# A change to a kernel

A Trainium2 kernel in Tile. Each change is traced through the code before it is run; then its result is given, and at the end why.

## The inputs

From the reference program:

~~~python
kernel_name = 'mk_adj_preln_d1_adj_256_f98fdc'
def setup_inputs(seed: int = 0):
    np.random.seed(seed)
    _w = jnp.asarray
    def _rec_inputs():
        import jax
        import jax.numpy as jnp
        _gk = jax.random.key(seed)
        x = -0.0005207 + 1.001 * jax.random.normal(jax.random.fold_in(_gk, 1), (3327, 256), jnp.float32)
        _a = jax.random.bernoulli(jax.random.fold_in(_gk, 2), 0.00120228, (3327, 3327))
        _a = jnp.logical_or(_a, jnp.eye(3327, dtype=bool))
        _af = _a.astype(jnp.float32)
        _af = _af * jax.random.uniform(jax.random.fold_in(_gk, 3), (3327, 3327), jnp.float32, 0.05, 1)
        adj = _af
        return x, adj
    x, adj = _rec_inputs()
    def _L0_gnn_setup():
        import jax, jax.numpy as jnp
        import numpy as np
        D_IN = 256
        D_ATTN = 64
        STEPS = 2
        TOP_P = 0.9
        TAU = 1.0
        LN_EPS = 1e-05
        N_NODES = 8192
        def _top_p_attention(X, W1, W2, W3):
            q = X @ W1.T @ W2.T
            k = X @ W3.T
            logits = q @ k.T / TAU
            probs = jax.nn.softmax(logits, axis=-1)
            idx = jnp.argsort(-probs, axis=-1)
            sp = jnp.take_along_axis(probs, idx, axis=-1)
            cs = jnp.cumsum(sp, axis=-1)
            keep_sorted = cs - sp < TOP_P
            rows = jnp.arange(probs.shape[0])[:, None]
            mask = jnp.zeros(probs.shape, dtype=bool).at[rows, idx].set(keep_sorted)
            A = probs * mask
            return A / jnp.maximum(A.sum(-1, keepdims=True), 1e-12)
        key = jax.random.key(seed)
        ks = jax.random.split(key, 8)
        N, d, da, steps = (N_NODES, D_IN, D_ATTN, STEPS)
        X = jax.random.normal(ks[0], (N, d), dtype=jnp.float32)
        S = jax.random.uniform(ks[1], (N, N), dtype=jnp.float32)
        W1 = jax.random.normal(ks[2], (da, d), dtype=jnp.float32) / np.sqrt(d)
        W2 = jax.random.normal(ks[3], (da, da), dtype=jnp.float32) / np.sqrt(da)
        W3 = jax.random.normal(ks[4], (da, d), dtype=jnp.float32) / np.sqrt(d)
        U1 = jax.random.normal(ks[5], (steps, d, d), dtype=jnp.float32) / np.sqrt(d)
        U2 = jax.random.normal(ks[6], (steps, d, d), dtype=jnp.float32) / np.sqrt(d)
        ln_g = jnp.ones((d,), dtype=jnp.float32)
        ln_b = jnp.zeros((d,), dtype=jnp.float32)
        return {'X': X, 'S': S, 'W1': W1, 'W2': W2, 'W3': W3, 'U1': U1, 'U2': U2, 'ln_g': ln_g, 'ln_b': ln_b}
    _L0_gnn_all = _L0_gnn_setup()
    _L0_gnn_in = {k: v for k, v in _L0_gnn_all.items() if k in ('W1', 'W2', 'W3', 'U1', 'U2', 'ln_g', 'ln_b', )}
    del _L0_gnn_all
    return {
        "x": x,
        "adj": adj,
        "L0_gnn_W1": _L0_gnn_in["W1"],
        "L0_gnn_W2": _L0_gnn_in["W2"],
        "L0_gnn_W3": _L0_gnn_in["W3"],
        "L0_gnn_U1": _L0_gnn_in["U1"],
        "L0_gnn_U2": _L0_gnn_in["U2"],
        "L0_gnn_ln_g": _L0_gnn_in["ln_g"],
        "L0_gnn_ln_b": _L0_gnn_in["ln_b"],
    }
~~~

## The kernel

This version passes the check below. Parts that the changes do not touch are left out, as marked.

~~~python
import math
from contextlib import ExitStack
import concourse.bass as bass
import concourse.tile as tile
from concourse import mybir
from concourse.masks import make_identity
from concourse._compat import with_exitstack
F32 = mybir.dt.float32
I32 = mybir.dt.int32
I16 = mybir.dt.int16
U8 = mybir.dt.uint8
AF = mybir.ActivationFunctionType
ALU = mybir.AluOpType
AX = mybir.AxisListType
PSUM = bass.MemoryType.PSUM
P = 128
N = 3327
D = 256
DA = 64
NT = (N + P - 1) // P
NP = NT * P
ND = D // P
TOP_P = 0.9
LN_EPS = 1e-5
SCALE = 1.9
BITS = 27
FIRST = 2.0 ** -7
# ... lines 28 to 42 left out
):
    nc = tc.nc
    const = ctx.enter_context(tc.tile_pool(name="const", bufs=1))
    nodes = ctx.enter_context(tc.tile_pool(name="nodes", bufs=1))
    epool = ctx.enter_context(tc.tile_pool(name="e", bufs=4))
    scan = ctx.enter_context(tc.tile_pool(name="scan", bufs=1))
    adjp = ctx.enter_context(tc.tile_pool(name="adjp", bufs=2))
    tpool = ctx.enter_context(tc.tile_pool(name="tpool", bufs=2))
    row = ctx.enter_context(tc.tile_pool(name="row", bufs=2))
    small = ctx.enter_context(tc.tile_pool(name="small", bufs=4))
    ps_l = ctx.enter_context(tc.tile_pool(name="ps_l", bufs=2, space=PSUM))
    ps_t = ctx.enter_context(tc.tile_pool(name="ps_t", bufs=2, space=PSUM))
    ps_a = ctx.enter_context(tc.tile_pool(name="ps_a", bufs=1, space=PSUM))
    ps_r = ctx.enter_context(tc.tile_pool(name="ps_r", bufs=1, space=PSUM))
    ps_m = ctx.enter_context(tc.tile_pool(name="ps_m", bufs=2, space=PSUM))
    x0 = nodes.tile([P, NT, D + 1], F32, tag="x0", name="x0")
    xf1 = nodes.tile([P, NT, D], F32, tag="xf1", name="xf1")
    xa1 = nodes.tile([P, NT, D + 1], F32, tag="xa1", name="xa1")
    kT = nodes.tile([DA, NP], F32, tag="kT", name="kT")
    rrs = nodes.tile([P, NT], F32, tag="rrs", name="rrs")
# ... lines 63 to 67 left out
    ident = const.tile([P, P], F32, tag="ident", name="ident")
    make_identity(nc, ident)
    w1 = const.tile([P, ND, DA], F32, tag="w1", name="w1")
    w3 = const.tile([P, ND, DA], F32, tag="w3", name="w3")
    w2 = const.tile([DA, DA], F32, tag="w2", name="w2")
# ... lines 73 to 75 left out
    u1 = const.tile([P, 2, ND, D], F32, tag="u1", name="u1")
    u2 = const.tile([P, 2, ND, D], F32, tag="u2", name="u2")
    gam = const.tile([P, D], F32, tag="gam", name="gam")
    bet = const.tile([P, D], F32, tag="bet", name="bet")
# ... lines 80 to 86 left out
    mhalf = const.tile([P, 1], F32, tag="mhalf", name="mhalf")
    nc.gpsimd.memset(mhalf, -0.5)
    def mean_rstd(rows):
        st = small.tile([P, 6], F32, tag="bn", name="st")
        mv = small.tile([P, 2], F32, tag="mv", name="mv")
        rstd = small.tile([P, 1], F32, tag="rstd", name="rstd")
        nc.vector.bn_stats(st, rows)
        nc.vector.bn_aggr(mv, st)
        nc.gpsimd.tensor_scalar(rstd, mv[:, 1:2], LN_EPS, None, ALU.add)
        nc.gpsimd.tensor_tensor(rstd, rstd, mhalf, ALU.pow)
        return mv[:, 0:1], rstd
    def transposed(rows):
        pt = ps_t.tile([P, 4, P], F32, tag="pt", name="pt")
        for c in range(ND):
            nc.tensor.transpose(pt[:, c, :], rows[:, c * P : (c + 1) * P], ident)
        xT = row.tile([P, ND, P], F32, tag="xT", name="xT", bufs=4)
        nc.scalar.copy(xT, pt[:, :ND, :])
        return xT
    def weights(xa, t, z):
        xT = transposed(xa[:, t, :D])
        pq = ps_m.tile([P, D], F32, tag="pm", name="pq")
        for c in range(ND):
            nc.tensor.matmul(pq[:DA, :P], w1[:, c, :], xT[:, c, :], start=c == 0, stop=c == ND - 1)
        q1 = row.tile([DA, P], F32, tag="q1", name="q1")
        nc.scalar.copy(q1, pq[:DA, :P])
        pq2 = ps_m.tile([P, D], F32, tag="pm", name="pq2")
        nc.tensor.matmul(pq2[:DA, :P], w2, q1, start=True, stop=True)
        qT = row.tile([DA, P], F32, tag="qT", name="qT")
        nc.scalar.copy(qT, pq2[:DA, :P])
        e = epool.tile([P, NP], F32, tag="e", name="e")
        for j in range(0, NP, 512):
            w = min(512, NP - j)
            pl = ps_l.tile([P, 512], F32, tag="pl", name="pl")
            nc.tensor.matmul(pl[:, :w], qT, kT[:, j : j + w], start=True, stop=True)
            nc.scalar.copy(e[:, j : j + w], pl[:, :w])
        bias = small.tile([P, 1], F32, tag="bias", name="bias")
        nc.vector.tensor_reduce(bias, e[:, :N], AX.X, ALU.max, negate=True)
        nc.vector.tensor_scalar(bias, bias, math.log(SCALE), None, ALU.add)
        nc.scalar.activation(e[:, :N], e[:, :N], AF.Exp, bias=bias, accum_out=z)
        nc.gpsimd.memset(e[:, N:NP], 0.0)
        return e
    def nucleus(es, z):
        n = len(es)
        thr = small.tile([P, 2], F32, tag="thr", name="thr")
        cand = small.tile([P, 2], F32, tag="cand", name="cand")
        ncand = small.tile([P, 2], F32, tag="ncand", name="ncand")
        over = small.tile([P, 2], F32, tag="over", name="over")
        cnt = small.tile([P, 2], F32, tag="cnt", name="cnt")
        mass = small.tile([P, 2], F32, tag="mass", name="mass")
        low = small.tile([P, 2], I32, tag="low", name="low")
# ... lines 137 to 139 left out
        for k in range(BITS - 1, -1, -1):
            nc.vector.tensor_scalar(ncand, cand, -1.0, None, ALU.mult)
            for a in range(n):
                ja = scan.tile([P, NP], U8, tag="ja", name="ja")
                nc.scalar.activation(ja, es[a], AF.Relu, bias=ncand[:, a : a + 1],
                                     accum_out=over[:, a : a + 1])
                jv = scan.tile([P, NP], U8, tag="jv", name="jv")
# ... lines 147 to 154 left out
        rc = small.tile([P, 2], F32, tag="rc", name="rc")
        nc.vector.reciprocal(rc, cand)
        nc.vector.tensor_scalar(ncand, cand, -1.0, None, ALU.mult)
        lim = small.tile([P, 2], F32, tag="lim", name="lim")
        for a in range(n):
# ... lines 160 to 163 left out
            eq = scan.tile([P, NP], U8, tag="jv", name="eq")
            nc.vector.tensor_scalar(eq, e, cand[:, c], None, ALU.is_equal)
            nth = scan.tile([P, NP], I16, tag="nth", name="nth")
# ... lines 167 to 173 left out
    def attend(e, xa, dst):
        pa = ps_a.tile([P, D + 1], F32, tag="pa", name="pa")
        for j0 in range(0, NT, 4):
            w = min(4, NT - j0)
            pt = ps_t.tile([P, 4, P], F32, tag="pt", name="pt")
            for j in range(w):
                nc.tensor.transpose(pt[:, j, :], e[:, (j0 + j) * P : (j0 + j + 1) * P], ident)
            eT = tpool.tile([P, 4, P], F32, tag="eT", name="eT", bufs=3)
            nc.scalar.copy(eT[:, :w, :], pt[:, :w, :])
            for j in range(w):
                nc.tensor.matmul(pa, eT[:, j, :], xa[:, j0 + j, :],
                                 start=j0 + j == 0, stop=j0 + j == NT - 1)
        ra = small.tile([P, 1], F32, tag="ra", name="ra")
        nc.vector.reciprocal(ra, pa[:, D : D + 1])
        nc.scalar.mul(dst, pa[:, :D], ra)
    def diffuse(xf, t, w, dst):
        pr = ps_r.tile([P, D + 1], F32, tag="pr", name="pr")
        half = NT // 2
        for h in range(2):
            at = adjp.tile([P, half, P], F32, tag="at", name="at")
            nc.sync.dma_start(at, adj[t, :, h * half : (h + 1) * half, :])
            for j in range(half):
                jj = h * half + j
                nc.tensor.matmul(pr[:, :w], at[:, j, :], xf[:, jj, :w],
                                 start=jj == 0, stop=jj == NT - 1)
        if w > D:
            rs = small.tile([P, 1], F32, tag="rs", name="rs")
            nc.vector.tensor_scalar(rs, pr[:, D : D + 1], 1.0, None, ALU.add)
            nc.vector.reciprocal(rrs[:, t : t + 1], rs)
        nc.vector.tensor_tensor(dst, pr[:, :D], xf[:, t, :D], ALU.add)
        nc.gpsimd.tensor_scalar(dst, dst, rrs[:, t : t + 1], None, ALU.mult)
# ... lines 205 to 208 left out
    def finish(t, xf2, xa2):
        parts = (
            (transposed(xf1[:, t, :]), u1, 0),
            (transposed(xa1[:, t, :D]), u2, 0),
            (transposed(xf2), u1, 1),
            (transposed(xa2), u2, 1),
        )
        pz = ps_m.tile([P, D], F32, tag="pm", name="pz")
        for i, (xT, u, n) in enumerate(parts):
            for c in range(ND):
                nc.tensor.matmul(pz, xT[:, c, :], u[:, n, c, :],
                                 start=i == 0 and c == 0, stop=i == 3 and c == ND - 1)
        y = row.tile([P, D], F32, tag="y", name="y")
        nc.vector.tensor_tensor(y, pz, x0[:, t, :D], ALU.add)
        xr = row.tile([P, D], F32, tag="xr", name="xr")
        nc.sync.dma_start(xr, x[t * P : (t + 1) * P])
        nc.gpsimd.tensor_tensor(xr, xr, bet, ALU.add)
        mean, rstd = mean_rstd(y)
        nc.vector.tensor_scalar(y, y, mean, rstd, ALU.subtract, ALU.mult)
        nc.gpsimd.tensor_tensor(y, y, gam, ALU.mult)
        nc.gpsimd.tensor_tensor(y, y, xr, ALU.add)
        h = min(P, N - t * P)
        nc.sync.dma_start(out[t * P : t * P + h], y[:h])
    groups = [tuple(range(t, min(NT, t + 2))) for t in range(0, NT, 2)]
    for step in range(2):
        xa = (x0, xa1)[step]
        xf = (x0, xf1)[step]
        for t in range(NT):
            xT = transposed(xa[:, t, :D])
            pk = ps_m.tile([P, D], F32, tag="pm", name="pk")
# ... lines 239 to 242 left out
        def start(g):
            z = small.tile([P, 2], F32, tag="z", name="z")
            return z, [weights(xa, t, z[:, i : i + 1]) for i, t in enumerate(groups[g])]
        ready = start(0)
        for g, ts in enumerate(groups):
# ... lines 248 to 251 left out
            for t in ts:
                if step == 0:
                    diffuse(xf, t, D + 1, xf1[:, t, :])
                else:
                    xf2s.append(row.tile([P, D], F32, tag="xf2", name="xf2"))
                    diffuse(xf, t, D, xf2s[-1])
            nucleus(es, z)
            for i, t in enumerate(ts):
                if step == 0:
                    attend(es[i], xa, xa1[:, t, :D])
                else:
                    xa2 = row.tile([P, D], F32, tag="xa2", name="xa2")
                    attend(es[i], xa, xa2)
                    finish(t, xf2s[i], xa2)
BIG = 1.0e30
SEG = 168
NSEG = -(-NP // SEG)
ROUNDS = 6
TOPK = 8 * ROUNDS
PG = (5.74843733, -6.98979285, 0.99704953, 5.43935628, -3.98711357)
PK = (3.57528079, -2.54929187, 0.86603878)
YLO, YHI = 0.003, 0.72
HALF = NT // 2
AD = 5
@with_exitstack
def guess_graph_layer(ctx, tc, x, adj, w1t, w2t, w3t, u1t, u2t, ln_g, ln_b, out, flag):
    nc = tc.nc
    const = ctx.enter_context(tc.tile_pool(name="const", bufs=1))
    nodes = ctx.enter_context(tc.tile_pool(name="nodes", bufs=1))
    epool = ctx.enter_context(tc.tile_pool(name="e", bufs=4))
    scan = ctx.enter_context(tc.tile_pool(name="scan", bufs=1))
    adjp = ctx.enter_context(tc.tile_pool(name="adjp", bufs=3))
    tpool = ctx.enter_context(tc.tile_pool(name="tpool", bufs=3))
    row = ctx.enter_context(tc.tile_pool(name="row", bufs=1))
    small = ctx.enter_context(tc.tile_pool(name="small", bufs=6))
    ps_l = ctx.enter_context(tc.tile_pool(name="ps_l", bufs=2, space=PSUM))
    ps_t = ctx.enter_context(tc.tile_pool(name="ps_t", bufs=2, space=PSUM))
    ps_a = ctx.enter_context(tc.tile_pool(name="ps_a", bufs=1, space=PSUM))
    ps_r = ctx.enter_context(tc.tile_pool(name="ps_r", bufs=1, space=PSUM))
    V, G, S, PE = nc.vector, nc.gpsimd, nc.scalar, nc.tensor
    x0 = nodes.tile([P, NT, D + 1], F32, tag="x0", name="x0")
    xf1 = nodes.tile([P, NT, D], F32, tag="xf1", name="xf1")
    xa1 = nodes.tile([P, NT, D + 1], F32, tag="xa1", name="xa1")
    keys = [nodes.tile([P, HALF, P], F32, tag=f"k{s}", name=f"k{s}") for s in range(2)]
    qry = nodes.tile([P, HALF, P], F32, tag="qry", name="qry")
    rrs = nodes.tile([P, NT], F32, tag="rrs", name="rrs")
# ... lines 298 to 301 left out
    ident = const.tile([P, P], F32, tag="ident", name="ident")
    make_identity(nc, ident)
    wk = const.tile([P, ND, 3 * DA], F32, tag="wk", name="wk")
# ... lines 305 to 308 left out
    w2d = const.tile([P, P], F32, tag="w2d", name="w2d")
# ... lines 310 to 312 left out
    u1 = const.tile([P, 2, ND, D], F32, tag="u1", name="u1")
    u2 = const.tile([P, 2, ND, D], F32, tag="u2", name="u2")
    gam = const.tile([P, D], F32, tag="gam", name="gam")
    bet = const.tile([P, D], F32, tag="bet", name="bet")
# ... lines 317 to 324 left out
    pwr = const.tile([P, 6], F32, tag="pwr", name="pwr")
    for k, c in enumerate((math.e, 1.0 / math.e, -0.5, 0.5, 0.25, -1.0)):
        G.memset(pwr[:, k : k + 1], c)
    ones = const.tile([P, 1], F32, tag="ones", name="ones")
    G.memset(ones, 1.0)
    fl = const.tile([P, 1], F32, tag="fl", name="fl")
    G.memset(fl, 0.0)
    gsum = const.tile([DA, 2, DA + 1], F32, tag="gsum", name="gsum")
    G.memset(gsum, 0.0)
    qm = const.tile([P, 2, 2 * DA + 1], F32, tag="qm", name="qm")
    bb = const.tile([P, TOPK + 1], F32, tag="bb", name="bb")
    G.memset(bb[:, 0:1], 0.0)
    pw = ps_t.tile([P, 4, P], F32, tag="pt", name="pw")
    PE.transpose(pw[:, 0, :], w2d, ident)
    w2x = const.tile([P, P], F32, tag="w2x", name="w2x")
    S.copy(w2x, pw[:, 0, :])
    def mean_rstd(rows):
        st = small.tile([P, 6], F32, tag="bn", name="st")
        mv = small.tile([P, 2], F32, tag="mv", name="mv")
        rstd = small.tile([P, 1], F32, tag="rstd", name="rstd")
        V.bn_stats(st, rows)
        V.bn_aggr(mv, st)
        G.tensor_scalar(rstd, mv[:, 1:2], LN_EPS, None, ALU.add)
        G.tensor_tensor(rstd, rstd, pwr[:, 2:3], ALU.pow)
        return mv[:, 0:1], rstd
    def transposed(rows):
        pt = ps_t.tile([P, 4, P], F32, tag="pt", name="pt")
        for c in range(ND):
            PE.transpose(pt[:, c, :], rows[:, c * P : (c + 1) * P], ident)
        xT = tpool.tile([P, ND, P], F32, tag="xT", name="xT", bufs=2)
        S.copy(xT, pt[:, :ND, :])
        return xT
    def prep(step, xa, t):
        h, j = divmod(t, HALF)
        xT = transposed(xa[:, t, :D])
        pk = ps_t.tile([P, 4, P], F32, tag="pt", name="pk")
        for c in range(ND):
            PE.matmul(pk[:, 0, :], wk[:, c, h * DA : h * DA + P], xT[:, c, :], start=c == 0, stop=c == ND - 1)
        for c in range(ND):
            PE.matmul(pk[:, 1, :DA], xT[:, c, :], wk[:, c, :DA], start=c == 0, stop=c == ND - 1)
        lo, hi = slice(0, DA), slice(DA, P)
        kp, qp = ((lo, hi), (hi, lo))[h]
        S.copy(keys[step][kp, j, :], pk[kp, 0, :])
        S.copy(qry[qp, j, :], pk[qp, 0, :])
        kr = small.tile([P, DA + 1], F32, tag="kr", name="kr", bufs=2)
        G.memset(kr[:, DA : DA + 1], 1.0)
        S.copy(kr[:, :DA], pk[:, 1, :DA])
        pg = ps_t.tile([P, 4, P], F32, tag="pt", name="pg")
        PE.matmul(pg[:DA, 0, : DA + 1], kr[:, :DA], kr, start=True, stop=True)
        V.tensor_tensor(gsum[:, step, :], gsum[:, step, :], pg[:DA, 0, : DA + 1], ALU.add)
    def moments(step):
        gs = small.tile([DA, DA + 1], F32, tag="gs", name="gs", bufs=1)
        V.tensor_scalar(gs, gsum[:, step, :], 1.0 / N, None, ALU.mult)
        pq = ps_t.tile([P, 4, P], F32, tag="pt", name="pq")
        PE.matmul(pq[:, 0, : DA + 1], w2x[:DA, :], gs, start=True, stop=True)
        V.tensor_copy(qm[:, step, :DA], w2d[:, :DA])
        V.tensor_copy(qm[:, step, DA:], pq[:, 0, : DA + 1])
    def weights(step, t):
        h, j = divmod(t, HALF)
        qp = slice(DA, P) if h == 0 else slice(0, DA)
        pq = ps_t.tile([P, 4, P], F32, tag="pt", name="pq")
        PE.matmul(pq[:, 0, :], w2d[qp, :], qry[qp, j, :], start=True, stop=True)
        PE.matmul(pq[:, 1:3, :].rearrange("p a b -> p (a b)")[:, : 2 * DA + 1], qry[qp, j, :],
                  qm[qp, step, :], start=True, stop=True)
        qT = tpool.tile([P, P], F32, tag="qT", name="qT", bufs=2)
        S.copy(qT, pq[:, 0, :])
        r = {}
        mq = small.tile([P, 2], F32, tag="mq", name="mq")
        qj = small.tile([P, DA], F32, tag="qj", name="qj", bufs=1)
        pr_ = pq[:, 1:3, :].rearrange("p a b -> p (a b)")
        V.tensor_copy(mq[:, 0:1], pr_[:, 2 * DA : 2 * DA + 1])
        qs = small.tile([P, DA], F32, tag="qs", name="qs", bufs=2)
        V.tensor_copy(qs, pr_[:, :DA])
        V.scalar_tensor_tensor(qj, qs, 1.0, pr_[:, DA : 2 * DA], ALU.mult, ALU.mult,
                               accum_out=mq[:, 1:2])
        e = epool.tile([P, NP], F32, tag="e", name="e")
        za = small.tile([P, 4], F32, tag="za", name="za")
        G.memset(e[:, N:NP], 0.0)
        w = HALF * P
        for n, c in enumerate(range(0, w, 512)):
            wd = min(512, w - c)
            pl = ps_l.tile([P, 2, 512], F32, tag="pl", name="pl")
# ... lines 407 to 414 left out
            else:
                zb = small.tile([P, 1], F32, tag="zb", name="zb")
                S.activation(e[:, c : c + wd], pl[:, 0, :wd], AF.Exp, accum_out=zb)
                S.activation(e[:, w + c : N], pl[:, 1, : wd - 1], AF.Exp, accum_out=za[:, n : n + 1])
                G.tensor_tensor(za[:, n : n + 1], za[:, n : n + 1], zb, ALU.add)
        g = small.tile([P, 24], F32, tag="g", name="g")
        col = lambda k: g[:, k : k + 1]
        m = mq[:, 0:1]
        G.tensor_tensor(g[:, 5:7], za[:, 0:2], za[:, 2:4], ALU.add)
        G.tensor_tensor(col(0), col(5), col(6), ALU.add)
        G.tensor_tensor(col(1), col(0), pwr[:, 5:6], ALU.pow)
        G.tensor_scalar(col(1), col(1), 10.0, None, ALU.mult)
        G.tensor_scalar(col(2), m, m, mq[:, 1:2], ALU.mult, ALU.subtract)
        G.tensor_scalar(col(2), col(2), -1.0e-6, None, ALU.min)
        G.tensor_scalar(col(3), col(2), -1.0, None, ALU.mult)
        G.tensor_tensor(col(3), col(3), pwr[:, 3:4], ALU.pow)
        G.tensor_scalar(col(5), col(2), -0.5, m, ALU.mult, ALU.add)
        G.tensor_tensor(col(5), pwr[:, 1:2], col(5), ALU.pow)
        G.tensor_scalar(col(5), col(5), col(0), 0.1 / N, ALU.mult, ALU.mult)
        G.tensor_scalar(col(5), col(5), YLO, YHI, ALU.max, ALU.min)
        G.tensor_tensor(col(4), col(5), pwr[:, 4:5], ALU.pow)
        y = col(4)
        G.tensor_scalar(col(6), y, PG[0], PG[1], ALU.mult, ALU.add)
        for a in PG[2:]:
            G.tensor_scalar(col(6), col(6), y, a, ALU.mult, ALU.add)
        G.tensor_scalar(col(8), col(6), col(3), m, ALU.mult, ALU.add)
        G.tensor_scalar(col(8), col(8), col(2), None, ALU.subtract)
        G.tensor_tensor(col(9), pwr[:, 0:1], col(8), ALU.pow)
        G.tensor_scalar(col(10), col(9), -1.0, None, ALU.mult)
# ... lines 444 to 446 left out
        r.update(e=e, g=g, col=col)
        return r
    def first(r):
        e, col = r["e"], r["col"]
        oa = small.tile([P, 2], F32, tag="oa", name="oa")
        ja = scan.tile([P, NP], U8, tag="ja", name="ja")
        S.activation(ja, e, AF.Relu, bias=col(10), accum_out=oa[:, 0:1])
        ja = scan.tile([P, NP], U8, tag="ja", name="ja")
        S.activation(ja, e, AF.Sign, bias=col(10), accum_out=oa[:, 1:2])
        G.tensor_scalar(col(5), oa[:, 1:2], 0.5, NP / 2.0, ALU.mult, ALU.add)
        G.tensor_scalar(col(5), col(5), col(9), oa[:, 0:1], ALU.mult, ALU.add)
        G.tensor_scalar(col(5), col(5), col(0), col(1), ALU.subtract, ALU.mult)
        G.tensor_scalar(col(12), col(5), -1.0, 0.1, ALU.mult, ALU.max)
        G.tensor_scalar(col(5), col(12), 10.0, None, ALU.min)
        G.tensor_tensor(col(5), col(5), col(11), ALU.pow)
        G.tensor_scalar(col(13), col(5), col(9), None, ALU.mult)
    def second(r):
        e, col = r["e"], r["col"]
        d1 = small.tile([P, 1], F32, tag="d1", name="d1")
        jv = scan.tile([P, NP], F32, tag="w", name="jv")
        V.scalar_tensor_tensor(jv, e, col(13), e, ALU.is_lt, ALU.mult, accum_out=d1)
        r1, c1 = col(14), col(13)
        G.tensor_scalar(r1, d1, col(1), 1.0e-6, ALU.mult, ALU.max)
        G.tensor_scalar(col(5), col(12), r1, None, ALU.subtract)
        G.tensor_scalar(col(6), col(12), 1.0, None, ALU.subtract)
        G.tensor_tensor(col(6), col(6), col(5), ALU.mult)
        G.tensor_scalar(col(5), col(5), col(5), 1.0e-12, ALU.mult, ALU.add)
        G.tensor_tensor(col(5), col(5), pwr[:, 5:6], ALU.pow)
        G.tensor_scalar(col(5), col(5), col(6), 0.7, ALU.mult, ALU.max)
        G.tensor_scalar(col(5), col(5), 1.5, None, ALU.min)
        G.tensor_scalar(col(5), col(5), col(11), -1.0, ALU.mult, ALU.mult)
        G.tensor_scalar(col(6), r1, -1.0, None, ALU.add)
        G.tensor_scalar(col(6), col(6), -1.0, col(6), ALU.mult, ALU.max)
        G.tensor_scalar(col(6), col(6), 0.2, 1.0, ALU.mult, ALU.add)
        G.tensor_scalar(col(7), c1, col(1), 14.0, ALU.mult, ALU.mult)
        G.tensor_tensor(col(6), col(6), col(7), ALU.add)
        G.tensor_tensor(col(7), r1, pwr[:, 5:6], ALU.pow)
        G.tensor_scalar(col(6), col(6), col(7), 0.1, ALU.mult, ALU.max)
        G.tensor_scalar(col(6), col(6), 10.0, None, ALU.min)
        G.tensor_tensor(col(6), col(6), col(5), ALU.pow)
        G.tensor_scalar(col(6), col(6), c1, None, ALU.mult)
        G.tensor_scalar(col(7), c1, 30.0, d1, ALU.mult, ALU.add)
        G.tensor_scalar(col(7), col(7), col(0), BIG, ALU.is_gt, ALU.mult)
        G.tensor_scalar(col(8), r1, 0.35, BIG, ALU.is_lt, ALU.mult)
        G.tensor_scalar(col(16), col(6), col(7), col(8), ALU.add, ALU.add)
    def settle(r, rows):
        e, col = r["e"], r["col"]
        d2 = small.tile([P, 1], F32, tag="d2", name="d2")
        need = small.tile([P, 1], F32, tag="need", name="need")
        w = scan.tile([P, NP], F32, tag="w", name="w")
        V.scalar_tensor_tensor(w, e, col(16), e, ALU.is_lt, ALU.mult, accum_out=d2)
        G.tensor_scalar(col(17), col(0), -0.1, None, ALU.mult)
        G.tensor_tensor(need, d2, col(17), ALU.add)
        cand = small.tile([P, NSEG * 8], F32, tag="cand", name="cand", bufs=1)
        for s in range(NSEG):
            V.max(cand[:, 8 * s : 8 * s + 8], w[:, s * SEG : min(NP, (s + 1) * SEG)])
        v = small.tile([P, 4], F32, tag="v", name="v")
        V.tensor_reduce(v[:, 0:1], cand.rearrange("p (s k) -> p s k", k=8)[:, :, 7], AX.X, ALU.max)
        for k in range(ROUNDS):
            b8 = bb[:, 1 + 8 * k : 9 + 8 * k]
            V.max(b8, cand)
            if k < ROUNDS - 1:
                V.match_replace(cand, b8, cand, 0.0)
        b = bb[:, 1 : TOPK + 1]
        cum = small.tile([P, TOPK], F32, tag="cum", name="cum", bufs=1)
        V.tensor_tensor_scan(cum, bb[:, :TOPK], bb[:, :TOPK], 0.0, ALU.add, ALU.max)
        dr = small.tile([P, TOPK], F32, tag="dr", name="dr", bufs=2)
        V.tensor_scalar(dr, cum, need, None, ALU.is_ge)
        V.scalar_tensor_tensor(cum, dr, BIG, b, ALU.mult, ALU.add)
        V.tensor_reduce(v[:, 1:2], cum, AX.X, ALU.min)
        V.tensor_tensor(cum, dr, b, ALU.mult)
        V.tensor_reduce(v[:, 2:3], cum, AX.X, ALU.max)
        V.scalar_tensor_tensor(e, e, v[:, 1:2], e, ALU.is_ge, ALU.mult)
        f = small.tile([P, 4], F32, tag="f", name="f")
        n = slice(0, rows)
        t = v[:, 1:2]
        G.tensor_scalar(f[:, 0:1], dr[:, TOPK - 1 : TOPK], 1.0, None, ALU.is_lt)
        G.tensor_scalar(f[:, 1:2], v[:, 0:1], t, f[:, 0:1], ALU.is_ge, ALU.add)
        G.tensor_scalar(f[:, 2:3], v[:, 2:3], t, f[:, 1:2], ALU.is_ge, ALU.add)
        G.tensor_scalar(f[:, 3:4], t, 0.5 * BIG, f[:, 2:3], ALU.is_ge, ALU.add)
        G.tensor_scalar(f[:, 0:1], col(0), 1.0e-30, f[:, 3:4], ALU.is_lt, ALU.add)
        G.tensor_tensor(fl[n], fl[n], f[n, 0:1], ALU.add)
    def attend(e, xa, dst, n):
        pa = ps_a.tile([P, D + 1], F32, tag="pa", name="pa")
        for j0 in range(0, NT, 4):
            w = min(4, NT - j0)
            pt = ps_t.tile([P, 4, P], F32, tag="pt", name="pt")
            for j in range(w):
                PE.transpose(pt[:, j, :], e[:, (j0 + j) * P : (j0 + j + 1) * P], ident)
            eT = tpool.tile([P, 4, P], F32, tag="eT", name="eT", bufs=3)
            S.copy(eT[:, :w, :], pt[:, :w, :])
            for j in range(w):
                PE.matmul(pa, eT[:, j, :], xa[:, j0 + j, :],
                          start=j0 + j == 0, stop=j0 + j == NT - 1)
        ra = small.tile([P, 1], F32, tag="ra", name="ra")
        V.reciprocal(ra, pa[:, D : D + 1])
        S.activation(dst[:n], pa[:n, :D], AF.Copy, scale=ra[:n])
    def diffuse(xf, t, w, dst):
        pr = ps_r.tile([P, D + 1], F32, tag="pr", name="pr")
        for j0 in range(0, NT, AD):
            n = min(AD, NT - j0)
            at = adjp.tile([P, AD, P], F32, tag="at", name="at")
            nc.sync.dma_start(at[:, :n], adj[t, :, j0 : j0 + n, :])
            for j in range(n):
                PE.matmul(pr[:, :w], at[:, j, :], xf[:, j0 + j, :w],
                          start=j0 + j == 0, stop=j0 + j == NT - 1)
        if w > D:
            rs = small.tile([P, 1], F32, tag="rs", name="rs")
            V.tensor_scalar(rs, pr[:, D : D + 1], 1.0, None, ALU.add)
            V.reciprocal(rrs[:, t : t + 1], rs)
        V.tensor_tensor(dst, pr[:, :D], xf[:, t, :D], ALU.add)
        G.tensor_scalar(dst, dst, rrs[:, t : t + 1], None, ALU.mult)
    def finish(t, xf2, xa2):
        parts = ((xf1[:, t, :], u1, 0), (xa1[:, t, :D], u2, 0), (xf2, u1, 1), (xa2, u2, 1))
        pz = ps_a.tile([P, D + 1], F32, tag="pa", name="pz")
        for i, (rows, u, n) in enumerate(parts):
            xT = transposed(rows)
            for c in range(ND):
                PE.matmul(pz[:, :D], xT[:, c, :], u[:, n, c, :],
                          start=i == 0 and c == 0, stop=i == 3 and c == ND - 1)
        y = row.tile([P, D], F32, tag="xa2", name="y")
        V.tensor_tensor(y, pz[:, :D], x0[:, t, :D], ALU.add)
        xr = row.tile([P, D], F32, tag="xr", name="xr")
        nc.sync.dma_start(xr, x[t * P : (t + 1) * P])
        G.tensor_tensor(xr, xr, bet, ALU.add)
        mean, rstd = mean_rstd(y)
        V.tensor_scalar(y, y, mean, rstd, ALU.subtract, ALU.mult)
        G.tensor_tensor(y, y, gam, ALU.mult)
        G.tensor_tensor(y, y, xr, ALU.add)
        h = min(P, N - t * P)
        nc.sync.dma_start(out[t * P : t * P + h], y[:h])
    for t in range(NT):
        mean, rstd = mean_rstd(x0[:, t, :D])
        nm = small.tile([P, 1], F32, tag="nm", name="nm")
# ... lines 581 to 583 left out
    rows_of = lambda t: min(P, N - t * P)
    live = {}
    def spread(step, t):
        if step == 0:
            diffuse(x0, t, D + 1, xf1[:, t, :])
        else:
            xf2 = row.tile([P, D], F32, tag="xf2", name="xf2", bufs=2)
            live["f", t] = xf2
            diffuse(xf1, t, D, xf2)
    def close(step, t):
        r = live.pop((step, t))
        if step == 0:
            attend(r["e"], x0, xa1[:, t, :D], rows_of(t))
            prep(1, xa1, t)
        else:
            xa2 = row.tile([P, D], F32, tag="xa2", name="xa2")
            attend(r["e"], xa1, xa2, P)
            finish(t, live.pop(("f", t)), xa2)
    for step in range(2):
        moments(step)
        for i in range(-3, NT + 1):
            if 0 <= i < NT:
                settle(live[step, i], rows_of(i))
            if 0 <= i + 1 < NT:
                second(live[step, i + 1])
            if i >= 1:
                close(step, i - 1)
            if 0 <= i + 3 < NT:
                live[step, i + 3] = weights(step, i + 3)
            if 0 <= i + 2 < NT:
                first(live[step, i + 2])
            if 0 <= i < NT:
                spread(step, i)
    pf = ps_t.tile([P, 4, P], F32, tag="pt", name="pf")
# ... lines 618 to 620 left out
def tile_graph_layer(ctx, tc, *args):
    keep = ctx.enter_context(tc.tile_pool(name="keep", bufs=1))
    flag = keep.tile([1, 1], I32, tag="flag", name="flag")
    guess_graph_layer(tc, *args, flag)
    failed = tc.nc.values_load(flag[0:1, 0:1], min_val=0, max_val=1 << 20)
    with tc.If(failed > 0):
        search_graph_layer(tc, *args)
def kernel(x, adj, L0_gnn_W1, L0_gnn_W2, L0_gnn_W3, L0_gnn_U1, L0_gnn_U2, L0_gnn_ln_g, L0_gnn_ln_b):
# ... lines 629 to 648 left out
    for name, a in given.items():
        a = np.ascontiguousarray(a)
        arrays[f"in_{name}"] = a
        args.append(nc.dram_tensor(f"in_{name}", a.shape, mybir.dt.from_np(a.dtype), kind="ExternalInput").ap())
    args.append(nc.dram_tensor("out_0", (N, D), F32, kind="ExternalOutput").ap())
# ... lines 654 to 658 left out
~~~

## The check

Each version is built for the chip and then run in the instruction-level simulator with its race detector on. The run must end, and the outputs must be finite and agree with the reference within bounds. A version can fail by a data race, a semaphore race, a deadlock, NaN or inf, wrong values, a read of memory that it has not written, or a refusal by the build. The simulator fills memory that was never written with NaN and refuses most reads of bytes that still belong to an earlier tile. Tile gives a tile its slot at its first write; tiles of one tag take their slots in the order in which the code first writes them, while other ready work may be reordered; a deadlock over slots is found when the kernel is built.

## Change 1, to the kernel above

~~~diff
--- before.py
+++ after.py
@@ -266,10 +266,10 @@
 BIG = 1.0e30
 SEG = 168
 NSEG = -(-NP // SEG)
-ROUNDS = 6
-TOPK = 8 * ROUNDS
-PG = (5.74843733, -6.98979285, 0.99704953, 5.43935628, -3.98711357)
+ROUNDS = (5, 6)
+PG = (0.72168716, 3.51308980, -3.48705157)
 PK = (3.57528079, -2.54929187, 0.86603878)
+TOPK = 8 * max(ROUNDS)
 YLO, YHI = 0.003, 0.72
 HALF = NT // 2
 AD = 5
@@ -283,7 +283,7 @@
     adjp = ctx.enter_context(tc.tile_pool(name="adjp", bufs=3))
     tpool = ctx.enter_context(tc.tile_pool(name="tpool", bufs=3))
     row = ctx.enter_context(tc.tile_pool(name="row", bufs=1))
-    small = ctx.enter_context(tc.tile_pool(name="small", bufs=6))
+    small = ctx.enter_context(tc.tile_pool(name="small", bufs=4))
     ps_l = ctx.enter_context(tc.tile_pool(name="ps_l", bufs=2, space=PSUM))
     ps_t = ctx.enter_context(tc.tile_pool(name="ps_t", bufs=2, space=PSUM))
     ps_a = ctx.enter_context(tc.tile_pool(name="ps_a", bufs=1, space=PSUM))
@@ -331,7 +331,8 @@
     G.memset(fl, 0.0)
     gsum = const.tile([DA, 2, DA + 1], F32, tag="gsum", name="gsum")
     G.memset(gsum, 0.0)
-    qm = const.tile([P, 2, 2 * DA + 1], F32, tag="qm", name="qm")
+    qm = const.tile([P, 2, 2 * DA + 2], F32, tag="qm", name="qm")
+    rec = const.tile([P, 2, 4, NT], F32, tag="rec", name="rec")
     bb = const.tile([P, TOPK + 1], F32, tag="bb", name="bb")
     G.memset(bb[:, 0:1], 0.0)
     pw = ps_t.tile([P, 4, P], F32, tag="pt", name="pw")
@@ -378,27 +379,26 @@
         pq = ps_t.tile([P, 4, P], F32, tag="pt", name="pq")
         PE.matmul(pq[:, 0, : DA + 1], w2x[:DA, :], gs, start=True, stop=True)
         V.tensor_copy(qm[:, step, :DA], w2d[:, :DA])
-        V.tensor_copy(qm[:, step, DA:], pq[:, 0, : DA + 1])
+        V.tensor_copy(qm[:, step, DA : 2 * DA + 1], pq[:, 0, : DA + 1])
+        V.tensor_scalar(qm[:, step, 2 * DA + 1 :], pq[:, 0, DA : DA + 1], -1.0, None, ALU.mult)
     def weights(step, t):
         h, j = divmod(t, HALF)
         qp = slice(DA, P) if h == 0 else slice(0, DA)
         pq = ps_t.tile([P, 4, P], F32, tag="pt", name="pq")
         PE.matmul(pq[:, 0, :], w2d[qp, :], qry[qp, j, :], start=True, stop=True)
-        PE.matmul(pq[:, 1:3, :].rearrange("p a b -> p (a b)")[:, : 2 * DA + 1], qry[qp, j, :],
-                  qm[qp, step, :], start=True, stop=True)
+        pr_ = pq[:, 1:3, :].rearrange("p a b -> p (a b)")
+        PE.matmul(pr_[:, : 2 * DA + 2], qry[qp, j, :], qm[qp, step, :], start=True, stop=True)
         qT = tpool.tile([P, P], F32, tag="qT", name="qT", bufs=2)
         S.copy(qT, pq[:, 0, :])
-        r = {}
-        mq = small.tile([P, 2], F32, tag="mq", name="mq")
+        mq = small.tile([P, 4], F32, tag="mq", name="mq")
         qj = small.tile([P, DA], F32, tag="qj", name="qj", bufs=1)
-        pr_ = pq[:, 1:3, :].rearrange("p a b -> p (a b)")
-        V.tensor_copy(mq[:, 0:1], pr_[:, 2 * DA : 2 * DA + 1])
-        qs = small.tile([P, DA], F32, tag="qs", name="qs", bufs=2)
+        V.tensor_copy(mq[:, 0:2], pr_[:, 2 * DA : 2 * DA + 2])
+        qs = small.tile([P, DA], F32, tag="qs", name="qs", bufs=1)
         V.tensor_copy(qs, pr_[:, :DA])
         V.scalar_tensor_tensor(qj, qs, 1.0, pr_[:, DA : 2 * DA], ALU.mult, ALU.mult,
-                               accum_out=mq[:, 1:2])
+                               accum_out=mq[:, 2:3])
         e = epool.tile([P, NP], F32, tag="e", name="e")
-        za = small.tile([P, 4], F32, tag="za", name="za")
+        za = small.tile([P, 5], F32, tag="za", name="za")
         G.memset(e[:, N:NP], 0.0)
         w = HALF * P
         for n, c in enumerate(range(0, w, 512)):
@@ -413,55 +413,64 @@
                 S.activation(e.rearrange("p (a n) -> p a n", a=2)[:, :, c : c + wd], pl[:, :, :wd],
                              AF.Exp, accum_out=za[:, n : n + 1])
             else:
-                zb = small.tile([P, 1], F32, tag="zb", name="zb")
-                S.activation(e[:, c : c + wd], pl[:, 0, :wd], AF.Exp, accum_out=zb)
-                S.activation(e[:, w + c : N], pl[:, 1, : wd - 1], AF.Exp, accum_out=za[:, n : n + 1])
-                G.tensor_tensor(za[:, n : n + 1], za[:, n : n + 1], zb, ALU.add)
+                S.activation(e[:, c : c + wd], pl[:, 0, :wd], AF.Exp, accum_out=za[:, 3:4])
+                S.activation(e[:, w + c : N], pl[:, 1, : wd - 1], AF.Exp, accum_out=za[:, 4:5])
         g = small.tile([P, 24], F32, tag="g", name="g")
         col = lambda k: g[:, k : k + 1]
-        m = mq[:, 0:1]
-        G.tensor_tensor(g[:, 5:7], za[:, 0:2], za[:, 2:4], ALU.add)
-        G.tensor_tensor(col(0), col(5), col(6), ALU.add)
-        G.tensor_tensor(col(1), col(0), pwr[:, 5:6], ALU.pow)
-        G.tensor_scalar(col(1), col(1), 10.0, None, ALU.mult)
-        G.tensor_scalar(col(2), m, m, mq[:, 1:2], ALU.mult, ALU.subtract)
-        G.tensor_scalar(col(2), col(2), -1.0e-6, None, ALU.min)
-        G.tensor_scalar(col(3), col(2), -1.0, None, ALU.mult)
-        G.tensor_tensor(col(3), col(3), pwr[:, 3:4], ALU.pow)
-        G.tensor_scalar(col(5), col(2), -0.5, m, ALU.mult, ALU.add)
+        m, nm, qq, Z = mq[:, 0:1], mq[:, 1:2], mq[:, 2:3], rec[:, step, 3, t : t + 1]
+        y = col(4)
+        G.tensor_scalar(col(2), m, nm, qq, ALU.mult, ALU.add)
+        G.tensor_tensor(col(3), col(2), pwr[:, 3:4], ALU.pow)
+        G.tensor_scalar(col(5), col(2), 0.5, m, ALU.mult, ALU.add)
         G.tensor_tensor(col(5), pwr[:, 1:2], col(5), ALU.pow)
-        G.tensor_scalar(col(5), col(5), col(0), 0.1 / N, ALU.mult, ALU.mult)
+        G.tensor_tensor(col(6), col(2), m, ALU.add)
+        G.tensor_tensor(g[:, 7:9], za[:, 0:2], za[:, 2:4], ALU.add)
+        G.tensor_tensor(col(7), col(7), za[:, 4:5], ALU.add)
+        G.tensor_tensor(Z, col(7), col(8), ALU.add)
+        G.tensor_scalar(col(5), col(5), Z, 0.1 / N, ALU.mult, ALU.mult)
         G.tensor_scalar(col(5), col(5), YLO, YHI, ALU.max, ALU.min)
-        G.tensor_tensor(col(4), col(5), pwr[:, 4:5], ALU.pow)
-        y = col(4)
-        G.tensor_scalar(col(6), y, PG[0], PG[1], ALU.mult, ALU.add)
-        for a in PG[2:]:
-            G.tensor_scalar(col(6), col(6), y, a, ALU.mult, ALU.add)
-        G.tensor_scalar(col(8), col(6), col(3), m, ALU.mult, ALU.add)
-        G.tensor_scalar(col(8), col(8), col(2), None, ALU.subtract)
-        G.tensor_tensor(col(9), pwr[:, 0:1], col(8), ALU.pow)
-        G.tensor_scalar(col(10), col(9), -1.0, None, ALU.mult)
+        G.tensor_tensor(y, col(5), pwr[:, 4:5], ALU.pow)
+        G.tensor_scalar(col(5), y, PG[0], PG[1], ALU.mult, ALU.add)
+        G.tensor_scalar(col(5), col(5), y, PG[2], ALU.mult, ALU.add)
+        G.tensor_scalar(col(5), col(5), col(3), col(6), ALU.mult, ALU.add)
+        G.tensor_tensor(col(9), pwr[:, 0:1], col(5), ALU.pow)
         G.tensor_scalar(col(7), y, -PK[0], -PK[1], ALU.mult, ALU.add)
         G.tensor_scalar(col(7), col(7), y, -PK[2], ALU.mult, ALU.add)
         G.tensor_scalar(col(11), col(7), col(3), None, ALU.mult)
-        r.update(e=e, g=g, col=col)
-        return r
-    def first(r):
+        G.tensor_tensor(col(1), Z, pwr[:, 5:6], ALU.pow)
+        G.tensor_scalar(col(1), col(1), 10.0, None, ALU.mult)
+        if step == 0:
+            G.tensor_scalar(col(10), col(9), col(1), 18.0, ALU.mult, ALU.mult)
+            G.tensor_scalar(col(10), col(10), 1.0, None, ALU.add)
+        return dict(e=e, g=g, col=col, Z=Z)
+    def first(step, r):
         e, col = r["e"], r["col"]
         oa = small.tile([P, 2], F32, tag="oa", name="oa")
-        ja = scan.tile([P, NP], U8, tag="ja", name="ja")
-        S.activation(ja, e, AF.Relu, bias=col(10), accum_out=oa[:, 0:1])
-        ja = scan.tile([P, NP], U8, tag="ja", name="ja")
-        S.activation(ja, e, AF.Sign, bias=col(10), accum_out=oa[:, 1:2])
-        G.tensor_scalar(col(5), oa[:, 1:2], 0.5, NP / 2.0, ALU.mult, ALU.add)
-        G.tensor_scalar(col(5), col(5), col(9), oa[:, 0:1], ALU.mult, ALU.add)
-        G.tensor_scalar(col(5), col(5), col(0), col(1), ALU.subtract, ALU.mult)
-        G.tensor_scalar(col(12), col(5), -1.0, 0.1, ALU.mult, ALU.max)
-        G.tensor_scalar(col(5), col(12), 10.0, None, ALU.min)
+        for k, f in enumerate((AF.Relu, AF.Sign)):
+            ja = scan.tile([P, NP], U8, tag="ja", name="ja")
+            S.activation(ja, e, f, bias=col(9), scale=-1.0, accum_out=oa[:, k : k + 1])
+            if k == 0:
+                yield
+        G.tensor_scalar(col(6), oa[:, 1:2], 0.5, NP / 2.0, ALU.mult, ALU.add)
+        G.tensor_scalar(col(5), col(6), col(9), oa[:, 0:1], ALU.mult, ALU.subtract)
+        G.tensor_scalar(col(12), col(5), col(1), 0.1, ALU.mult, ALU.max)
+        if step == 1:
+            G.tensor_scalar(col(5), col(12), 10.0, None, ALU.min)
+            G.tensor_tensor(col(5), col(5), col(11), ALU.pow)
+            G.tensor_scalar(col(13), col(5), col(9), None, ALU.mult)
+            return
+        G.tensor_scalar(col(5), col(12), -1.0, None, ALU.add)
+        G.tensor_scalar(col(7), col(5), 0.5, None, ALU.mult)
+        G.tensor_scalar(col(5), col(5), col(7), col(10), ALU.mult, ALU.add)
+        G.tensor_tensor(col(5), col(5), pwr[:, 5:6], ALU.pow)
+        G.tensor_scalar(col(5), col(5), col(12), 0.1, ALU.mult, ALU.max)
         G.tensor_tensor(col(5), col(5), col(11), ALU.pow)
-        G.tensor_scalar(col(13), col(5), col(9), None, ALU.mult)
+        G.tensor_scalar(col(7), col(6), NP - 15.5, BIG, ALU.is_gt, ALU.mult)
+        G.tensor_scalar(col(8), col(12), 0.35, BIG, ALU.is_lt, ALU.mult)
+        G.tensor_scalar(col(5), col(5), col(9), col(7), ALU.mult, ALU.add)
+        G.tensor_tensor(col(16), col(5), col(8), ALU.add)
     def second(r):
-        e, col = r["e"], r["col"]
+        e, col, Z = r["e"], r["col"], r["Z"]
         d1 = small.tile([P, 1], F32, tag="d1", name="d1")
         jv = scan.tile([P, NP], F32, tag="w", name="jv")
         V.scalar_tensor_tensor(jv, e, col(13), e, ALU.is_lt, ALU.mult, accum_out=d1)
@@ -473,71 +482,84 @@
         G.tensor_scalar(col(5), col(5), col(5), 1.0e-12, ALU.mult, ALU.add)
         G.tensor_tensor(col(5), col(5), pwr[:, 5:6], ALU.pow)
         G.tensor_scalar(col(5), col(5), col(6), 0.7, ALU.mult, ALU.max)
-        G.tensor_scalar(col(5), col(5), 1.5, None, ALU.min)
-        G.tensor_scalar(col(5), col(5), col(11), -1.0, ALU.mult, ALU.mult)
+        G.tensor_scalar(col(5), col(5), 1.5, col(11), ALU.min, ALU.mult)
         G.tensor_scalar(col(6), r1, -1.0, None, ALU.add)
         G.tensor_scalar(col(6), col(6), -1.0, col(6), ALU.mult, ALU.max)
         G.tensor_scalar(col(6), col(6), 0.2, 1.0, ALU.mult, ALU.add)
         G.tensor_scalar(col(7), c1, col(1), 14.0, ALU.mult, ALU.mult)
         G.tensor_tensor(col(6), col(6), col(7), ALU.add)
-        G.tensor_tensor(col(7), r1, pwr[:, 5:6], ALU.pow)
-        G.tensor_scalar(col(6), col(6), col(7), 0.1, ALU.mult, ALU.max)
+        G.tensor_tensor(col(6), col(6), pwr[:, 5:6], ALU.pow)
+        G.tensor_scalar(col(6), col(6), r1, 0.1, ALU.mult, ALU.max)
         G.tensor_scalar(col(6), col(6), 10.0, None, ALU.min)
         G.tensor_tensor(col(6), col(6), col(5), ALU.pow)
-        G.tensor_scalar(col(6), col(6), c1, None, ALU.mult)
         G.tensor_scalar(col(7), c1, 30.0, d1, ALU.mult, ALU.add)
-        G.tensor_scalar(col(7), col(7), col(0), BIG, ALU.is_gt, ALU.mult)
+        G.tensor_scalar(col(7), col(7), Z, BIG, ALU.is_gt, ALU.mult)
         G.tensor_scalar(col(8), r1, 0.35, BIG, ALU.is_lt, ALU.mult)
-        G.tensor_scalar(col(16), col(6), col(7), col(8), ALU.add, ALU.add)
-    def settle(r, rows):
-        e, col = r["e"], r["col"]
+        G.tensor_scalar(col(6), col(6), c1, col(7), ALU.mult, ALU.add)
+        G.tensor_tensor(col(16), col(6), col(8), ALU.add)
+    def settle(step, t, r):
+        e, col, Z = r["e"], r["col"], r["Z"]
+        n = 8 * ROUNDS[step]
         d2 = small.tile([P, 1], F32, tag="d2", name="d2")
         need = small.tile([P, 1], F32, tag="need", name="need")
         w = scan.tile([P, NP], F32, tag="w", name="w")
         V.scalar_tensor_tensor(w, e, col(16), e, ALU.is_lt, ALU.mult, accum_out=d2)
-        G.tensor_scalar(col(17), col(0), -0.1, None, ALU.mult)
-        G.tensor_tensor(need, d2, col(17), ALU.add)
+        G.tensor_scalar(need, Z, -0.1, d2, ALU.mult, ALU.add)
         cand = small.tile([P, NSEG * 8], F32, tag="cand", name="cand", bufs=1)
         for s in range(NSEG):
             V.max(cand[:, 8 * s : 8 * s + 8], w[:, s * SEG : min(NP, (s + 1) * SEG)])
-        v = small.tile([P, 4], F32, tag="v", name="v")
-        V.tensor_reduce(v[:, 0:1], cand.rearrange("p (s k) -> p s k", k=8)[:, :, 7], AX.X, ALU.max)
-        for k in range(ROUNDS):
+        at = lambda k: rec[:, step, k, t : t + 1]
+        V.tensor_reduce(at(0), cand.rearrange("p (s k) -> p s k", k=8)[:, :, 7], AX.X, ALU.max)
+        for k in range(ROUNDS[step]):
             b8 = bb[:, 1 + 8 * k : 9 + 8 * k]
             V.max(b8, cand)
-            if k < ROUNDS - 1:
+            if k < ROUNDS[step] - 1:
                 V.match_replace(cand, b8, cand, 0.0)
-        b = bb[:, 1 : TOPK + 1]
+        b = bb[:, 1 : n + 1]
         cum = small.tile([P, TOPK], F32, tag="cum", name="cum", bufs=1)
-        V.tensor_tensor_scan(cum, bb[:, :TOPK], bb[:, :TOPK], 0.0, ALU.add, ALU.max)
-        dr = small.tile([P, TOPK], F32, tag="dr", name="dr", bufs=2)
-        V.tensor_scalar(dr, cum, need, None, ALU.is_ge)
-        V.scalar_tensor_tensor(cum, dr, BIG, b, ALU.mult, ALU.add)
-        V.tensor_reduce(v[:, 1:2], cum, AX.X, ALU.min)
-        V.tensor_tensor(cum, dr, b, ALU.mult)
-        V.tensor_reduce(v[:, 2:3], cum, AX.X, ALU.max)
-        V.scalar_tensor_tensor(e, e, v[:, 1:2], e, ALU.is_ge, ALU.mult)
-        f = small.tile([P, 4], F32, tag="f", name="f")
-        n = slice(0, rows)
-        t = v[:, 1:2]
-        G.tensor_scalar(f[:, 0:1], dr[:, TOPK - 1 : TOPK], 1.0, None, ALU.is_lt)
-        G.tensor_scalar(f[:, 1:2], v[:, 0:1], t, f[:, 0:1], ALU.is_ge, ALU.add)
-        G.tensor_scalar(f[:, 2:3], v[:, 2:3], t, f[:, 1:2], ALU.is_ge, ALU.add)
-        G.tensor_scalar(f[:, 3:4], t, 0.5 * BIG, f[:, 2:3], ALU.is_ge, ALU.add)
-        G.tensor_scalar(f[:, 0:1], col(0), 1.0e-30, f[:, 3:4], ALU.is_lt, ALU.add)
-        G.tensor_tensor(fl[n], fl[n], f[n, 0:1], ALU.add)
-    def attend(e, xa, dst, n):
+        V.tensor_tensor_scan(cum[:, :n], bb[:, :n], bb[:, :n], 0.0, ALU.add, ALU.max)
+        dr = small.tile([P, TOPK], F32, tag="dr", name="dr", bufs=1)
+        V.tensor_scalar(dr[:, :n], cum[:, :n], need, None, ALU.is_ge)
+        V.scalar_tensor_tensor(cum[:, :n], dr[:, :n], BIG, b, ALU.mult, ALU.add)
+        V.tensor_reduce(at(1), cum[:, :n], AX.X, ALU.min)
+        V.scalar_tensor_tensor(e, e, at(1), e, ALU.is_ge, ALU.mult)
+        V.tensor_tensor(cum[:, :n], dr[:, :n], b, ALU.mult)
+        V.tensor_reduce(at(2), cum[:, :n], AX.X, ALU.max)
+    def prove(step):
+        v8, t, tn, Z = (rec[:, step, k, :] for k in range(4))
+        ok = small.tile([P, NT], F32, tag="cum", name="ok", bufs=1)
+        o2 = small.tile([P, NT], F32, tag="dr", name="o2", bufs=1)
+        V.tensor_tensor(ok, v8, t, ALU.is_lt)
+        V.tensor_tensor(o2, tn, t, ALU.is_lt)
+        V.tensor_tensor(ok, ok, o2, ALU.mult)
+        for a, c, op in ((tn, 0.0, ALU.is_gt), (t, 0.5 * BIG, ALU.is_lt),
+                         (Z, 1.0e-30, ALU.is_gt), (Z, BIG, ALU.is_lt)):
+            V.scalar_tensor_tensor(ok, a, c, ok, op, ALU.mult)
+        V.tensor_scalar(ok, ok, 0.5, None, ALU.is_lt)
+        n = N - (NT - 1) * P
+        f = small.tile([P, 1], F32, tag="f", name="f")
+        V.tensor_reduce(f, ok[:, : NT - 1], AX.X, ALU.add)
+        V.tensor_tensor(fl, fl, f, ALU.add)
+        V.tensor_tensor(fl[:n], fl[:n], ok[:n, NT - 1 :], ALU.add)
+    def attend(e, xa, dst, n, fill):
         pa = ps_a.tile([P, D + 1], F32, tag="pa", name="pa")
-        for j0 in range(0, NT, 4):
+        starts = list(range(0, NT, 4))
+        def turn(j0):
             w = min(4, NT - j0)
             pt = ps_t.tile([P, 4, P], F32, tag="pt", name="pt")
             for j in range(w):
                 PE.transpose(pt[:, j, :], e[:, (j0 + j) * P : (j0 + j + 1) * P], ident)
             eT = tpool.tile([P, 4, P], F32, tag="eT", name="eT", bufs=3)
             S.copy(eT[:, :w, :], pt[:, :w, :])
-            for j in range(w):
+            return eT
+        eT = turn(0)
+        for k, j0 in enumerate(starts):
+            nxt = turn(starts[k + 1]) if k + 1 < len(starts) else None
+            fill(k)
+            for j in range(min(4, NT - j0)):
                 PE.matmul(pa, eT[:, j, :], xa[:, j0 + j, :],
                           start=j0 + j == 0, stop=j0 + j == NT - 1)
+            eT = nxt
         ra = small.tile([P, 1], F32, tag="ra", name="ra")
         V.reciprocal(ra, pa[:, D : D + 1])
         S.activation(dst[:n], pa[:n, :D], AF.Copy, scale=ra[:n])
@@ -550,12 +572,15 @@
             for j in range(n):
                 PE.matmul(pr[:, :w], at[:, j, :], xf[:, j0 + j, :w],
                           start=j0 + j == 0, stop=j0 + j == NT - 1)
+                if j0 + j < NT - 1:
+                    yield
+        rr = rrs[:, t : t + 1]
         if w > D:
             rs = small.tile([P, 1], F32, tag="rs", name="rs")
             V.tensor_scalar(rs, pr[:, D : D + 1], 1.0, None, ALU.add)
-            V.reciprocal(rrs[:, t : t + 1], rs)
-        V.tensor_tensor(dst, pr[:, :D], xf[:, t, :D], ALU.add)
-        G.tensor_scalar(dst, dst, rrs[:, t : t + 1], None, ALU.mult)
+            V.reciprocal(rr, rs)
+        S.activation(dst, pr[:, :D], AF.Copy, scale=rr)
+        V.scalar_tensor_tensor(dst, xf[:, t, :D], rr, dst, ALU.mult, ALU.add)
     def finish(t, xf2, xa2):
         parts = ((xf1[:, t, :], u1, 0), (xa1[:, t, :D], u2, 0), (xf2, u1, 1), (xa2, u2, 1))
         pz = ps_a.tile([P, D + 1], F32, tag="pa", name="pz")
@@ -585,35 +610,44 @@
     live = {}
     def spread(step, t):
         if step == 0:
-            diffuse(x0, t, D + 1, xf1[:, t, :])
-        else:
-            xf2 = row.tile([P, D], F32, tag="xf2", name="xf2", bufs=2)
-            live["f", t] = xf2
-            diffuse(xf1, t, D, xf2)
-    def close(step, t):
-        r = live.pop((step, t))
-        if step == 0:
-            attend(r["e"], x0, xa1[:, t, :D], rows_of(t))
-            prep(1, xa1, t)
-        else:
-            xa2 = row.tile([P, D], F32, tag="xa2", name="xa2")
-            attend(r["e"], xa1, xa2, P)
-            finish(t, live.pop(("f", t)), xa2)
+            return diffuse(x0, t, D + 1, xf1[:, t, :])
+        live["f", t] = row.tile([P, D], F32, tag="xf2", name="xf2", bufs=3)
+        return diffuse(xf1, t, D, live["f", t])
+    def run(work, n):
+        for _ in range(n):
+            next(work, None)
     for step in range(2):
         moments(step)
-        for i in range(-3, NT + 1):
+        work = iter(())
+        for i in range(-2, NT + 1):
             if 0 <= i < NT:
-                settle(live[step, i], rows_of(i))
-            if 0 <= i + 1 < NT:
+                settle(step, i, live[step, i])
+            meas = first(step, live[step, i + 1]) if 0 <= i + 1 < NT else iter(())
+            work = spread(step, i + 1) if 0 <= i + 1 < NT else iter(())
+            def fill(k):
+                run(work, (4, 4, 4, 4, 4, 3, 0)[k])
+                if k in (1, 3):
+                    next(meas, None)
+            if i >= 1:
+                t = i - 1
+                r = live.pop((step, t))
+                if step == 0:
+                    attend(r["e"], x0, xa1[:, t, :D], rows_of(t), fill)
+                else:
+                    xa2 = row.tile([P, D], F32, tag="xa2", name="xa2")
+                    attend(r["e"], xa1, xa2, P, fill)
+            run(meas, 3)
+            if step == 1 and 0 <= i + 1 < NT:
                 second(live[step, i + 1])
+            if 0 <= i + 2 < NT:
+                live[step, i + 2] = weights(step, i + 2)
+            run(work, NT)
             if i >= 1:
-                close(step, i - 1)
-            if 0 <= i + 3 < NT:
-                live[step, i + 3] = weights(step, i + 3)
-            if 0 <= i + 2 < NT:
-                first(live[step, i + 2])
-            if 0 <= i < NT:
-                spread(step, i)
+                if step == 0:
+                    prep(1, xa1, t)
+                else:
+                    finish(t, live.pop(("f", t)), xa2)
+        prove(step)
     pf = ps_t.tile([P, 4, P], F32, tag="pt", name="pf")
     PE.matmul(pf[:1, 0, :1], fl, ones, start=True, stop=True)
     V.tensor_copy(flag, pf[:1, 0, :1])
~~~

### Trace

1. Hunks in order.
 - Constants: `ROUNDS = (5, 6)`, TOPK stays 48, `PG` has three terms.
 - `small` goes from 6 to 4 slots; `qm` row 129 to 130; new `rec` [P,2,4,26].
 - `moments`, `weights`: a negated mean column, `mq` [P,4], `za` [P,5], no `zb`, the variance sign flipped and its clamp removed, Z kept in `rec`.
 - `first`: a generator with `scale=-1.0`; step 0 writes `col(16)` directly.
 - `second`: exponent and base inverted. `settle`: writes `rec`, n = 40 or 48. `prove`: new flag logic.
 - `attend`: transposes one block ahead plus `fill`. `diffuse`: a generator with a ScalarE evacuation.
 - Main loop: lead reduced by one, `xf2` bufs 3.

2. Space, in bytes per partition. Thirteen 32-byte tags (bn, mv, rstd, mq, za, oa, d1, d2, need, f, rs, ra, nm) lose two slots: 832. `g` loses 192, `zb` 192, `v` 192, `qs` 256, `dr` 192. The total freed is 1856. Added are 1024 for the third `xf2` and 832 for `rec`, also 1856. `qm` grows from 1032 to 1040, and both pad to 1056. The sum is level.

3. Does any matmul leave its bank? `pq` is [P,4,P] fp32, 2048 bytes. The output `pr_[:, : 2 * DA + 2]` covers elements 128 to 257 of 512. The second `start=True` clears bits that the finished first group no longer needs. All of `qm` has a writer: 0:64, 64:129, and 129 from the negated column.

4. Generator counts. NT = 26, and `diffuse` yields 25 times, so 26 calls finish it. At i = -1 there is no `attend`, and `run(work, NT)` supplies exactly 26. At i = 10 the fills take 4+4+4+4+4+3+0 = 23, and the final run finishes the rest. At i = 26 `work` is empty. `meas` advances at k = 1 and k = 3, then `run(meas, 3)` drains it before `second`.

5. Are there slot cycles? In iteration i, `e` is live for i-1, i, i+1; `attend(i-1)` comes before `weights(i+2)`, so three or four slots suffice. `g` behaves alike with 4. `xf2` is held for i-1, i, i+1: three slots. `pr` closes before the next iteration opens another. `pa` is finished before `pz`. `pt` holds two transposed blocks, and each is freed by its `S.copy` into one of three `eT` slots. `xa2` is read by its transposes before `y` is written in the same tag.

6. Could the interleaved `pr` and `pa` groups clear each other's bits? They sit in pools `ps_r` and `ps_a`, hence in separate banks. The Trainium skill's PSUM page limits `first_mm` clearing to one bank.

7. `qry` is overwritten by `prep(1, xa1, i-1)` after `weights(0, i+2)` was emitted. The slice for i-1 was read three iterations earlier, and Tile orders the write after that read.

8. Arithmetic for real rows. `cnt*thr - sum(relu(thr-e))` is the mass below thr, and pad zeros cancel. In `second`, `(r1/c)` raised to a negative exponent equals the old inverse to the positive one. `diffuse` gives `pr*rr + xf*rr`, as before. The variance `qq - m*m` loses its clamp; normal-sized logits keep it positive.

9. `prove`: every `rec` entry is written for all 26 tiles. `tn > 0` replaces the last-`dr` test, since `tn` is 0 when nothing is dropped. Partition 127 of tile 25 is excluded by n = 127. A bad guess raises the flag and takes the search path.

10. What happens in that excluded row, 3327? Host padding and the normalization are left out. `xr` reads x up to row 3328, so x is padded; with zero padding q = 0. Then m = 0, variance 0, `col(3)` = 0. Every real-column e is exp(0) = 1, Z = 3327, `col(9)` = e^0 = 1, `col(11)` = -0.

11. Step 0, `first` on that row: Relu(1-e) sums to 1 from the one pad column, and Sign sums to 1. `col(6)` = 1664.5, `col(12)` = 1663.5*10/3327 = 5. The correction is 0.55^(-0) = 1. `col(7)`: 1664.5 > 3312.5 is false; `col(8)`: 5 < 0.35 is false. So `col(16)` = 1.

12. `settle`: `e < 1` selects only the pad zero, so d2 = 0, need = -332.7, every candidate is dropped and `at(1)` = 1e30. `(e >= 1e30) * e` makes the whole row 0. In `attend(…, rows_of(25))`, `pa[127, D]` = 0 and `V.reciprocal(ra, pa[:, D : D + 1])` covers all 128 partitions, producing inf. `dst[:n]` with n = 127 keeps it out of xa1, but inf is in `ra`.

13. Was that so before? The old clamp gave sd 1e-3 and thr 0.9987; the first correction lifted it just above 1. Then `c1*30 + d1 > Z` set BIG, need was 0.9Z, nothing was dropped and the row kept its ones. The denominator was finite. In new step 1, d1 = 0 gives r1 = 1e-6 < 0.35, so BIG is set and the row survives. Only step 0 lost this rescue.

14. Forecast: slots, banks, bounds and real-row arithmetic close. The one open fault is the inf in `ra` at step 0, tile 25, partition 127. It holds on every schedule if the padding is zero and if the check watches intermediates. Both conditions are unseen, so the margin is narrow, leaning to a non-finite value on the way.

Verdict before the run: it produces NaN or inf (chance of passing: 46 in 100).

### Result

The version passed the check. It also gave the right result on a Trainium2 chip.

## Why change 1 passed

A near version was refused by the build:

~~~text
ValueError: Not enough space for pool "small" with 5.59375 kb per partition, max_allocated=0 in MemoryType.SB. There was 4.5 kb per partition left
  Pool allocated at kernel.py:286
  line 689, in kernel: tile_graph_layer(tc, *args)
~~~

From that version to this one:

~~~diff
--- before.py
+++ after.py
@@ -284,5 +284,5 @@
     tpool = ctx.enter_context(tc.tile_pool(name="tpool", bufs=3))
     row = ctx.enter_context(tc.tile_pool(name="row", bufs=1))
-    small = ctx.enter_context(tc.tile_pool(name="small", bufs=6))
+    small = ctx.enter_context(tc.tile_pool(name="small", bufs=4))
     ps_l = ctx.enter_context(tc.tile_pool(name="ps_l", bufs=2, space=PSUM))
     ps_t = ctx.enter_context(tc.tile_pool(name="ps_t", bufs=2, space=PSUM))
@@ -528,6 +528,6 @@
     def prove(step):
         v8, t, tn, Z = (rec[:, step, k, :] for k in range(4))
-        ok = small.tile([P, NT], F32, tag="ok", name="ok", bufs=1)
-        o2 = small.tile([P, NT], F32, tag="o2", name="o2", bufs=1)
+        ok = small.tile([P, NT], F32, tag="cum", name="ok", bufs=1)
+        o2 = small.tile([P, NT], F32, tag="dr", name="o2", bufs=1)
         V.tensor_tensor(ok, v8, t, ALU.is_lt)
         V.tensor_tensor(o2, tn, t, ALU.is_lt)
~~~

Space was the tightest place. The rule comes from the message: the pool must fit in what is left, 4.5 KiB, or 4608 bytes per partition. With tags padded to 32 bytes, the near version sums exactly to its message. Thirteen 32-byte tags and `g` (96 bytes) at six slots give 3072. `kr`, `gs`, `qj`, `qs`, `cand`, `cum` and `dr` give 2400, and `ok` and `o2` give 256. That is 5728 bytes, or 5.59375 KiB.

With `bufs=4` the first part falls to 2048. Putting `ok` and `o2` under `tag="cum"` and `tag="dr"` costs nothing, since 104 bytes fit in 192. The total is 4448, leaving 160 bytes. By the same count, either edit alone fails: 5472 with only the retag, 4704 with only four slots (neither was run).

The retag is safe by order. `prove(step)` follows the last `settle` of its step, and `ok` and `o2` sit in different single-slot tags, so both can live together. Four slots suffice for `g`, because its last reader is `settle`, and `settle(step, i, live[step, i])` comes before `weights(step, i + 2)` in the same iteration. `za` and `mq` are read only inside `weights`.

In step 0, where step 12 places the inf, the odd lane 127 of the last tile goes no further than `ra`: `S.activation(dst[:n], pa[:n, :D], AF.Copy, scale=ra[:n])` stops at 127 rows. In step 1 `attend` gets `P`, so that lane does enter `xa2`; by step 13 it is finite there, and `y[:h]` drops it from the output. `ok[:n, NT - 1 :]` keeps it out of the flag in both steps.

The trace in hindsight. Step 14 went wrong. It turned the possible inf of step 12 into the forecast, although step 12 had itself quoted `dst[:n]`, which keeps that lane out of `xa1`. It assumed zero padding and a check that rejects a discarded lane, and neither is printed.

Steps 11 and 12 also rest on exact equality: Exp(0) and `G.tensor_tensor(col(9), pwr[:, 0:1], col(5), ALU.pow)` must both be 1. A `col(16)` slightly above the row's e would select the row, leave `dr` at 0 and keep its ones. "Holds on every schedule" was therefore too strong. Whether the inf arose is not shown by the result.

Step 2's sum is right: 1856 bytes freed and 1856 added. It did not say that the balance depends on `ok` and `o2` reusing `cum` and `dr`. Separate tags would have added 256 bytes. Step 5 tested slots but never visited this reuse, whose safety the printed call order of `settle` and `prove` shows.

To carry over. When a change adds buffers to a nearly full SBUF and pays by cutting slots and sharing tags, add up the padded bytes tag by tag and check the lifetimes of each shared tag. Before forecasting a failure from a padding lane, follow it to its last reader and see whether a slice drops it.
